# A change to a kernel

A Trainium2 kernel in Tile for eight cores. Each change is traced through the code before it is run; then its result is given, and at the end why.

## The inputs

From the reference program:

~~~python
kernel_name = 'mk_sandwich_d1_jaxref_r4_9d0476'
~~~

The reference program's inputs, by name, type and shape, before any split over the cores:

~~~text
L0_attn_x: bfloat16 [4, 1024, 256]
L0_attn_W_dq: bfloat16 [64, 256]
L0_attn_W_uq: bfloat16 [256, 64]
L0_attn_W_dkv: bfloat16 [64, 256]
L0_attn_W_uk: bfloat16 [256, 64]
L0_attn_W_uv: bfloat16 [256, 64]
L0_attn_W_o: bfloat16 [256, 256]
L0_ffn_Wg: bfloat16 [256, 8]
L0_ffn_gamma: bfloat16 [8, 256]
L0_ffn_beta: bfloat16 [8, 256]
L0_ffn_W1: bfloat16 [8, 256, 1024]
L0_ffn_b1: bfloat16 [8, 1024]
L0_ffn_W2: bfloat16 [8, 1024, 256]
L0_ffn_b2: bfloat16 [8, 256]
~~~

## The kernel

This version passes the check below.

~~~python
import numpy as np
import ml_dtypes
import concourse.bass as bass
from concourse import mybir
F32 = mybir.dt.float32
BF16 = mybir.dt.bfloat16
F16 = mybir.dt.float16
ALU = mybir.AluOpType
ACTF = mybir.ActivationFunctionType
AX = mybir.AxisListType
def input_shard_spec():
    return {"L0_attn_x": (("core_a", "core_b"), None, None)}
def kernel(tc, ins, outs):
    nc = tc.nc
    out = outs[0]
    x = ins["L0_attn_x"]
    NE, D, FF = 8, 256, 1024
    C = 112
    p_idx = np.arange(128)
    ident_np = np.eye(128, dtype=np.float32).astype(ml_dtypes.bfloat16)
    blk_np = np.repeat((p_idx[:, None] // 16 == np.arange(8)[None, :])[:, :, None], 128, axis=2)
    blk_np = blk_np.reshape(128, 1024).astype(np.float16)
    dm = np.zeros((2, 128, 64), np.float32)
    for hh in range(2):
        dm[hh] = np.where(p_idx[:, None] <= 2 * np.arange(64)[None, :] + hh, 0.0, -60000.0)
    dm_np = dm.astype(np.float16)
    tri_np = (p_idx[:, None] < p_idx[None, :]).astype(np.float32)
    pack_np = np.concatenate(
        [tri_np, np.ones((128, 128)), np.tile(np.arange(1, C + 1)[None, :], (128, 1))],
        axis=1,
    ).astype(ml_dtypes.bfloat16)
    dmq_np = np.zeros((2, 128, 1792), np.float32)
    for hh in range(2):
        dmq_np[hh] = np.where(np.arange(1792)[None, :] - 768 <= 2 * p_idx[:, None] + hh, 0.0, -1e30)
    dmq_d = nc.inline_tensor(dmq_np.astype(ml_dtypes.bfloat16), name="c_dmq")
    id_d = nc.inline_tensor(ident_np, name="c_id")
    pack_d = nc.inline_tensor(pack_np, name="c_pack")
    blk_d = nc.inline_tensor(blk_np, name="c_blk")
    dm_d = nc.inline_tensor(dm_np, name="c_dm")
    half = nc.sync.partition_id() % 2
    half_pe = nc.tensor.partition_id() % 2
    with tc.block(schedule_with_timeline_sim=True):
        with (
            tc.sbuf_pool(name="const", bufs=1) as cp,
            tc.sbuf_pool(name="work", bufs=2) as wp,
            tc.sbuf_pool(name="prob", bufs=4) as pp,
            tc.psum_pool(name="ps_s", bufs=2) as ps_s,
            tc.psum_pool(name="ps_o", bufs=1) as ps_o,
            tc.psum_pool(name="ps_m", bufs=3) as ps_m,
        ):
            x_sb = cp.tile([128, 8, 256], BF16, name="x_sb")
            x_own = cp.tile([128, 4, 256], BF16, name="x_own")
            xv = x[0].rearrange("(t p) c -> p t c", p=128)
            nc.sync.dma_start(out=x_sb[:, 0:2, :], in_=xv[:, 0:2, :])
            wdq = cp.tile([64, 256], BF16, name="wdq")
            wdkv = cp.tile([64, 256], BF16, name="wdkv")
            wuq = cp.tile([128, 2, 64], BF16, name="wuq")
            wuk = cp.tile([128, 2, 64], BF16, name="wuk")
            wuv = cp.tile([128, 2, 64], BF16, name="wuv")
            wo = cp.tile([128, 2, 256], BF16, name="wo")
            ident_t = cp.tile([128, 128], BF16, name="ident")
            ident = ident_t[:]
            pack = cp.tile([128, 256 + C], BF16, name="pack")
            tri = pack[:, 0:128]
            ones = pack[:, 128:256]
            iota1 = pack[:, 256 : 256 + C]
            nc.scalar.dma_start(out=ident, in_=id_d[:])
            nc.scalar.dma_start(out=wdkv[:], in_=ins["L0_attn_W_dkv"][:])
            nc.sync.dma_start(out=wdq[:], in_=ins["L0_attn_W_dq"][:])
            nc.scalar.dma_start(out=wuq[:], in_=ins["L0_attn_W_uq"][:].rearrange("(a p) l -> p a l", p=128))
            nc.sync.dma_start(out=wuk[:], in_=ins["L0_attn_W_uk"][:].rearrange("(a p) l -> p a l", p=128))
            blk = cp.tile([128, 8, 128], F16, name="blk")
            nc.scalar.dma_start(out=blk[:], in_=blk_d[:].rearrange("p (i q) -> p i q", i=8))
            nc.sync.dma_start(out=x_sb[:, 2:4, :], in_=xv[:, 2:4, :])
            dmask = cp.tile([128, 64], F16, name="dmask")
            nc.sync.dma_start(out=dmask[:], in_=dm_d[bass.ds(half, 1), :, :].squeeze(0))
            nc.scalar.dma_start(out=wuv[:], in_=ins["L0_attn_W_uv"][:].rearrange("(a p) l -> p a l", p=128))
            nc.scalar.dma_start(out=wo[:], in_=ins["L0_attn_W_o"][:].rearrange("(a p) l -> p a l", p=128))
            nc.sync.dma_start(out=x_sb[:, 4:8, :], in_=xv[:, 4:8, :])
            xo = x[0].rearrange("(j p h) c -> h p j c", p=128, h=2)
            nc.sync.dma_start(out=x_own[:], in_=xo[bass.ds(half, 1), :, :, :].squeeze(0))
            nc.sync.dma_start(out=pack[:], in_=pack_d[:])
            nhalf = cp.tile([128, 8], F32, name="nhalf")
            nc.gpsimd.memset(nhalf[:], -0.5)
            warm = cp.tile([128, 1], F32, name="warm")
            nc.scalar.activation(warm[:], nhalf[:, 0:1], ACTF.Exp)
            wg = cp.tile([128, 2, 8], BF16, name="wg")
            nc.sync.dma_start(out=wg[:], in_=ins["L0_ffn_Wg"][:].rearrange("(a p) e -> p a e", p=128))
            vecs = cp.tile([128, 128], BF16, name="vecs")
            nc.gpsimd.memset(vecs[:], 0.0)
            nc.sync.dma_start(out=vecs[0:16, :], in_=ins["L0_ffn_gamma"][:].rearrange("e (a p) -> (e a) p", p=128))
            nc.sync.dma_start(out=vecs[16:32, :], in_=ins["L0_ffn_beta"][:].rearrange("e (a p) -> (e a) p", p=128))
            nc.sync.dma_start(out=vecs[32:96, :], in_=ins["L0_ffn_b1"][:].rearrange("e (a p) -> (e a) p", p=128))
            nc.sync.dma_start(out=vecs[96:112, :], in_=ins["L0_ffn_b2"][:].rearrange("e (a p) -> (e a) p", p=128))
            w1 = cp.tile([128, NE, 2, FF], BF16, name="w1")
            w2 = cp.tile([128, NE, 8, D], BF16, name="w2")
            for e in range(NE):
                nc.sync.dma_start(out=w1[:, e], in_=ins["L0_ffn_W1"][e].rearrange("(a p) f -> p a f", p=128))
                nc.sync.dma_start(out=w2[:, e], in_=ins["L0_ffn_W2"][e].rearrange("(a p) d -> p a d", p=128))
            ident16 = cp.tile([128, 128], F16, name="ident16")
            nc.scalar.copy(ident16[:], ident)
            v_aug = cp.tile([128, 8, 16, 17], BF16, name="v_aug")
            nc.gpsimd.memset(v_aug[:, :, :, 16:17], 1.0)
            def rpow(dst, src, eps):
                n = src.shape[-1]
                t = wp.tile([128, 8], F32, name="rp_t")
                nc.vector.tensor_scalar(t[:, 0:n], src, eps, None, ALU.add)
                nc.gpsimd.tensor_tensor(dst, t[:, 0:n], nhalf[:, 0:n], ALU.pow)
            wT = cp.tile([128, 2, 128], BF16, name="wT")
            pw = ps_m.tile([128, 2, 128], BF16, tag="m")
            for a in range(2):
                nc.tensor.transpose(pw[:, a, 0:64], wdq[:, a * 128 : (a + 1) * 128], ident[0:64, 0:64])
                nc.tensor.transpose(pw[:, a, 64:128], wdkv[:, a * 128 : (a + 1) * 128], ident[0:64, 0:64])
            nc.scalar.copy(wT[:], pw[:])
            wuqT = cp.tile([64, 2, 128], BF16, name="wuqT")
            pu = ps_m.tile([64, 2, 128], BF16, tag="m")
            for a in range(2):
                nc.tensor.transpose(pu[:, a, :], wuq[:, a, :], ident)
            nc.scalar.copy(wuqT[:], pu[:])
            z16 = cp.tile([64, 64], F16, name="z16")
            pz = ps_m.tile([64, 64], F32, tag="m")
            for a in range(2):
                nc.tensor.matmul(pz[:], lhsT=wuq[:, a, :], rhs=wuk[:, a, :], start=(a == 0), stop=(a == 1))
            nc.scalar.copy(z16[:], pz[:])
            mk = cp.tile([64, 256], F16, name="mk")
            pm = ps_m.tile([64, 256], F32, tag="m")
            nc.tensor.matmul(pm[:], lhsT=z16[:], rhs=wdq[:], start=True, stop=True)
            nc.scalar.copy(mk[:], pm[:])
            woT = cp.tile([128, 2, 256], BF16, name="woT")
            veff = cp.tile([64, 256], F16, name="veff")
            def prep_veff():
                pwo = ps_m.tile([128, 2, 256], BF16, tag="m")
                for a in range(2):
                    for b in range(2):
                        nc.tensor.transpose(pwo[:, a, b * 128 : (b + 1) * 128], wo[:, b, a * 128 : (a + 1) * 128], ident)
                nc.scalar.copy(woT[:], pwo[:])
                pv = ps_m.tile([64, 256], F32, tag="m")
                for a in range(2):
                    nc.tensor.matmul(pv[:], lhsT=wuv[:, a, :], rhs=woT[:, a, :], start=(a == 0), stop=(a == 1))
                nc.scalar.copy(veff[:], pv[:])
            vecT = cp.tile([128, 112], F32, name="vecT")
            b1T = cp.tile([128, 64], BF16, name="b1T")
            nb1 = cp.tile([128, 64], F32, name="nb1")
            def prep_vecs():
                pvt = ps_m.tile([128, 128], BF16, tag="m")
                nc.tensor.transpose(pvt[:], vecs[:], ident)
                nc.vector.tensor_copy(vecT[:], pvt[:, 0:112])
                nc.vector.tensor_copy(b1T[:], pvt[:, 32:96])
                nc.gpsimd.tensor_scalar(nb1[:], vecT[:, 32:96], -1.0, 0.0, ALU.mult, ALU.add)
            kT = cp.tile([128, 2, 1024], F16, name="kT")
            qm_all = cp.tile([128, 4, 2, 8, 128], F16, name="qm_all")
            def prep(j):
                on_act = nc.scalar.copy
                on_dve = nc.vector.tensor_copy
                early = on_act if j < 2 else on_dve
                h = wp.tile([128, 2, 256], F16, name="h")
                mv = wp.tile([128, 2, 2], F32, name="mv")
                rs = wp.tile([128, 2], F32, name="rs")
                for u in range(2):
                    st = wp.tile([128, 6], F32, name="st")
                    nc.vector.bn_stats(out=st[:], in_=x_sb[:, 2 * j + u, :])
                    nc.vector.bn_aggr(out=mv[:, u, :], in_=st[:])
                rpow(rs[:], mv[:, :, 1], 1e-5)
                if j == 0:
                    for u in range(2):
                        nc.vector.tensor_scalar(
                            h[:, u, :], x_sb[:, 2 * j + u, :], mv[:, u, 0:1], rs[:, u : u + 1], ALU.subtract, ALU.mult
                        )
                else:
                    nmr = wp.tile([128, 2], F32, name="nmr")
                    nc.vector.scalar_tensor_tensor(nmr[:], mv[:, :, 0], -1.0, rs[:], ALU.mult, ALU.mult)
                    for u in range(2):
                        nc.gpsimd.tensor_scalar(
                            h[:, u, :], x_sb[:, 2 * j + u, :], rs[:, u : u + 1], nmr[:, u : u + 1], ALU.mult, ALU.add
                        )
                ph = ps_m.tile([128, 2, 256], F16, tag="m")
                for u in range(2):
                    for a in range(2):
                        nc.tensor.transpose(
                            ph[:, a, u * 128 : (u + 1) * 128], h[:, u, a * 128 : (a + 1) * 128], ident16[:]
                        )
                hT = wp.tile([128, 2, 256], F16, name="hT")
                on_dve(hT[:], ph[:])
                pc = ps_m.tile([64, 256], F32, tag="m")
                for a in range(2):
                    nc.tensor.matmul(pc[:], lhsT=wT[:, a, 64:128], rhs=hT[:, a, :], start=(a == 0), stop=(a == 1))
                pa = ps_m.tile([64, 128], F32, tag="m")
                for a in range(2):
                    own = hT[:, a, :].rearrange("p (q h) -> p q h", h=2)[:, :, bass.ds(half_pe, 1)]
                    nc.tensor.matmul(
                        pa[:], lhsT=wT[:, a, 0:64], rhs=own.rearrange("p q h -> p (q h)"), start=(a == 0), stop=(a == 1)
                    )
                ca = wp.tile([64, 256], F16, name="ca")
                on_dve(ca[:], pc[:])
                aq = wp.tile([64, 128], F16, name="aq")
                early(aq[:], pa[:])
                pq = ps_m.tile([128, 2, 128], F32, tag="m")
                for g in range(2):
                    nc.tensor.matmul(pq[:, g, :], lhsT=wuqT[:, g, :], rhs=aq[:], start=True, stop=True)
                pk = ps_m.tile([128, 2, 256], F32, tag="m")
                for g in range(2):
                    nc.tensor.matmul(pk[:, g, :], lhsT=mk[:, g * 128 : (g + 1) * 128], rhs=ca[:], start=True, stop=True)
                qT = wp.tile([128, 2, 128], F16, name="qT")
                on_dve(qT[:], pq[:])
                early(kT[:, 0, j * 256 : (j + 1) * 256], pk[:, 0, :])
                qm = qm_all[:, j]
                for g in range(2):
                    eng = nc.gpsimd if (j > 1 or (j == 1 and g == 1)) else nc.vector
                    eng.tensor_tensor(
                        qm[:, g], qT[:, g, :].unsqueeze(1).to_broadcast([128, 8, 128]), blk[:], ALU.mult
                    )
                    if g == 0:
                        early(kT[:, 1, j * 256 : (j + 1) * 256], pk[:, 1, :])
                if j == 0:
                    prep_veff()
                pvv = ps_m.tile([128, 2, 256], F32, tag="m")
                for u in range(2):
                    nc.tensor.matmul(pvv[:, u, :], lhsT=ca[:, u * 128 : (u + 1) * 128], rhs=veff[:], start=True, stop=True)
                on_act(v_aug[:, 2 * j : 2 * j + 2, :, 0:16], pvv[:].rearrange("p u (h d) -> p u h d", d=16))
            pend = [cp.tile([128, 16, 128], BF16, name=f"pend{i}") for i in range(2)]
            def attention(j, hook=None):
                qm = qm_all[:, j]
                o = ps_o.tile([128, 16, 17], F32, name="o")
                first = [True]
                chunks = [(kb, g) for kb in range(2 * j + 1) for g in range(2)] + [(2 * j + 1, None)]
                def scores(kb, g):
                    s = ps_s.tile([128, 2, 512], F32, name="s")
                    end = g is None
                    masked = kb >= 2 * j
                    for n in range(2):
                        gg = n if end else g
                        rhs = qm[:, gg, :, 64:128] if end else qm[:, gg, 4 * n : 4 * n + 4, :]
                        nc.tensor.matmul(
                            s[:, n, :],
                            lhsT=kT[:, gg, kb * 128 : (kb + 1) * 128],
                            rhs=rhs,
                            start=True,
                            stop=not masked,
                        )
                        if masked:
                            nh = 8 if end else 4
                            dst = s[:, n, :].rearrange("p (i q) -> p i q", i=nh)[:, :, 0:64]
                            nc.tensor.matmul(
                                dst,
                                lhsT=ident16[:],
                                rhs=dmask[:].unsqueeze(1).to_broadcast([128, nh, 64]),
                                start=False,
                                stop=True,
                            )
                    if not end:
                        p = pp.tile([128, 8, 128], BF16, name="p")
                        nc.scalar.activation(
                            p[:], s[:].rearrange("p a (i q) -> p (a i) q", q=128), ACTF.Exp, scale=0.25
                        )
                    else:
                        p = pend[j % 2]
                        nc.scalar.activation(
                            p[:, :, 64:128], s[:].rearrange("p a (i q) -> p (a i) q", q=64), ACTF.Exp, scale=0.25
                        )
                    return p
                def pvmm(kb, g, p, last):
                    heads = range(16) if g is None else range(8 * g, 8 * g + 8)
                    for n, hd in enumerate(heads):
                        nc.tensor.matmul(
                            o[:, hd, :],
                            lhsT=p[:, n, :],
                            rhs=v_aug[:, kb, hd, :],
                            start=first[0],
                            stop=last,
                            skip_group_check=True,
                        )
                        first[0] = False
                prev = None
                for c in chunks:
                    p = scores(*c)
                    if prev is not None:
                        pvmm(*prev, False)
                    if hook is not None:
                        hook()
                    prev = (*c, p)
                pvmm(*prev, True)
                return o
            x1 = cp.tile([128, 4, 256], F32, name="x1")
            sh = cp.tile([128, 4], F32, name="sh")
            xf = cp.tile([128, 4, 256], F32, name="xf")
            xh = cp.tile([128, 4, 256], F16, name="xh")
            cw16 = cp.tile([128, 4, 8], F16, name="cw16")
            mask = cp.tile([128, 4, 8], BF16, name="mask")
            oh = cp.tile([128, 4, NE, C], BF16, name="oh")
            iota8 = cp.tile([128, 8], F32, name="iota8")
            nc.gpsimd.iota(iota8[:], pattern=[[1, 8]], base=0, channel_multiplier=0, allow_small_or_imprecise_dtypes=True)
            rl_all = cp.tile([128, 4, 16], F32, name="rl_all")
            pos_all = cp.tile([128, 4, 8], BF16, name="pos_all")
            etile = cp.tile([128, 1], F32, name="etile")
            nc.gpsimd.memset(etile[:], float(np.e))
            def at(t, j):
                return t[:, j] if isinstance(j, int) else t[:, bass.ds(j, 1)].squeeze(1)
            def post(j, o, fb=None):
                x1j, shj, xoj = at(x1, j), at(sh, j).unsqueeze(1), at(x_own, j)
                if fb is None:
                    rl, xfj, xhj, cwj = rl_all[:, j, :], xf[:, j, :], xh[:, j, :], cw16[:, j, :]
                else:
                    rl, xfj, xhj, cwj = fb
                nc.vector.reciprocal(rl, o[:, :, 16])
                y = wp.tile([128, 16, 16], F32, name="y")
                nc.vector.tensor_tensor(y[:], o[:, :, 0:16], rl.unsqueeze(2).to_broadcast([128, 16, 16]), ALU.mult)
                yf = y[:].rearrange("p h d -> p (h d)")
                st = wp.tile([128, 6], F32, name="st2")
                mv = wp.tile([128, 2], F32, name="mv2")
                rs = wp.tile([128, 1], F32, name="rs2")
                nc.vector.bn_stats(out=st[:], in_=yf)
                nc.vector.bn_aggr(out=mv[:], in_=st[:])
                rpow(rs[:], mv[:, 1:2], 1e-5)
                nc.vector.scalar_tensor_tensor(x1j, yf, rs[:, 0:1], xoj, ALU.mult, ALU.add)
                nc.gpsimd.tensor_tensor(shj, mv[:, 0:1], rs[:], ALU.mult)
                st1 = wp.tile([128, 6], F32, name="st3")
                mv1 = wp.tile([128, 2], F32, name="mv3")
                r1 = wp.tile([128, 1], F32, name="r1")
                nc.vector.bn_stats(out=st1[:], in_=x1j)
                nc.vector.bn_aggr(out=mv1[:], in_=st1[:])
                rpow(r1[:], mv1[:, 1:2], 1e-5)
                nc.vector.tensor_scalar(xfj, x1j, mv1[:, 0:1], r1[:, 0:1], ALU.subtract, ALU.mult)
                vx = wp.tile([128, 1], F32, name="vx")
                nc.vector.tensor_scalar(vx[:], r1[:], r1[:, 0:1], mv1[:, 1:2], ALU.mult, ALU.mult)
                rh = wp.tile([128, 1], F32, name="rh")
                rpow(rh[:], vx[:], 1e-6)
                rinv = wp.tile([128, 1], F32, name="rinv")
                nc.vector.reciprocal(rinv[:], rh[:])
                nc.vector.tensor_scalar(xhj, xfj, rh[:, 0:1], None, ALU.mult)
                px = ps_m.tile([128, 2, 128], F16, tag="m")
                for a in range(2):
                    nc.tensor.transpose(px[:, a, :], xhj[:, a * 128 : (a + 1) * 128], ident16[:])
                xhT = wp.tile([128, 2, 128], F16, name="xhT")
                nc.vector.tensor_copy(xhT[:], px[:])
                pg = ps_m.tile([128, 8], F32, tag="m")
                for a in range(2):
                    nc.tensor.matmul(pg[:], lhsT=xhT[:, a, :], rhs=wg[:, a, :], start=(a == 0), stop=(a == 1))
                top = wp.tile([128, 8], F32, name="top")
                nc.vector.max(out=top[:], in_=pg[:])
                ix = wp.tile([128, 8], mybir.dt.uint32, name="ix")
                nc.vector.max_index(out=ix[:], in_max=top[:], in_values=pg[:])
                ixf = wp.tile([128, 2], F32, name="ixf")
                nc.vector.tensor_copy(ixf[:], ix[:, 0:2])
                dlt = wp.tile([128, 1], F32, name="dlt")
                nc.vector.tensor_scalar(dlt[:], top[:, 1:2], top[:, 0:1], rinv[:, 0:1], ALU.subtract, ALU.mult)
                ex = wp.tile([128, 1], F32, name="ex")
                nc.gpsimd.tensor_tensor(ex[:], etile[:], dlt[:], ALU.pow)
                wts = wp.tile([128, 2], F32, name="wts")
                nc.vector.tensor_scalar(wts[:, 1:2], ex[:], 1.0, None, ALU.add)
                nc.vector.reciprocal(wts[:, 0:1], wts[:, 1:2])
                nc.vector.tensor_tensor(wts[:, 1:2], ex[:], wts[:, 0:1], ALU.mult)
                c1 = wp.tile([128, 8], F32, name="c1")
                nc.vector.tensor_scalar(c1[:], iota8[:], ixf[:, 0:1], wts[:, 0:1], ALU.is_equal, ALU.mult)
                c2 = wp.tile([128, 8], F32, name="c2")
                nc.vector.tensor_scalar(c2[:], iota8[:], ixf[:, 1:2], wts[:, 1:2], ALU.is_equal, ALU.mult)
                nc.vector.tensor_tensor(cwj, c1[:], c2[:], ALU.add)
                if fb is not None:
                    return
                nc.vector.tensor_scalar(mask[:, j, :], cw16[:, j, :], 0.0, None, ALU.is_gt)
                pr = ps_m.tile([128, 8], F32, tag="m")
                nc.tensor.matmul(pr[:], lhsT=tri, rhs=mask[:, j, :], start=True, stop=(j % 2 == 0))
                if j % 2 == 1:
                    nc.tensor.matmul(pr[:], lhsT=ones, rhs=mask[:, j - 1, :], start=False, stop=True)
                pos = pos_all[:, j, :]
                nc.vector.scalar_tensor_tensor(pos, pr[:], 1.0, mask[:, j, :], ALU.add, ALU.mult)
                nc.vector.tensor_tensor(
                    oh[:, j],
                    iota1.unsqueeze(1).to_broadcast([128, NE, C]),
                    pos.unsqueeze(2).to_broadcast([128, NE, C]),
                    ALU.is_equal,
                )
            b2p = cp.tile([8, 256], F16, name="b2p")
            def prep_b2():
                pb = ps_m.tile([128, 2, 8], F32, tag="m")
                for e in range(NE):
                    for a in range(2):
                        for f in range(8):
                            nc.tensor.matmul(
                                pb[:, a, e : e + 1],
                                lhsT=w2[:, e, f, a * 128 : (a + 1) * 128],
                                rhs=b1T[:, 8 * e + f : 8 * e + f + 1],
                                start=(f == 0),
                                stop=(f == 7),
                            )
                bt = wp.tile([128, 2, 8], F16, name="bt")
                nc.vector.tensor_tensor(bt[:], pb[:], vecT[:, 96:112].rearrange("p (e a) -> p a e", a=2), ALU.add)
                pbt = ps_m.tile([8, 256], F16, tag="m")
                for a in range(2):
                    nc.tensor.transpose(pbt[:, a * 128 : (a + 1) * 128], bt[:, a, :], ident16[:])
                nc.vector.tensor_copy(b2p[:], pbt[:])
            acc = cp.tile([128, 4, 256], F32, name="acc")
            outb = cp.tile([128, 4, 256], BF16, name="outb")
            def ffn(j0, late):
                tiles = (j0, j0 + 1)
                def evac_copy(dst, src):
                    if late:
                        nc.scalar.copy(dst, src)
                    else:
                        nc.vector.tensor_copy(dst, src)
                xn = wp.tile([128, 2, NE, C], BF16, name="xn", bufs=1)
                for a in range(2):
                    for hf in range(2):
                        px = ps_m.tile([128, 4, C], F32, tag="m")
                        for n, j in enumerate(tiles):
                            nc.tensor.matmul(
                                px[:],
                                lhsT=xh[:, j, a * 128 : (a + 1) * 128],
                                rhs=oh[:, j, 4 * hf : 4 * hf + 4, :],
                                start=(n == 0),
                                stop=(n == 1),
                            )
                        for i in range(4):
                            e = 4 * hf + i
                            ga = vecT[:, 2 * e + a : 2 * e + a + 1]
                            be = vecT[:, 16 + 2 * e + a : 17 + 2 * e + a]
                            if late and i % 2:
                                nc.scalar.activation(xn[:, a, e, :], px[:, i, :], ACTF.Identity, bias=be, scale=ga)
                            else:
                                nc.vector.tensor_scalar(xn[:, a, e, :], px[:, i, :], ga, be, ALU.mult, ALU.add)
                        yield
                oht = wp.tile([128, 2, NE, 128], BF16, name="oht", bufs=1)
                cwT = wp.tile([8, 2, 128], F16, name="cwT")
                pws = ps_m.tile([128, 8], F32, tag="m")
                for e in range(NE):
                    for n, j in enumerate(tiles):
                        nc.tensor.matmul(
                            pws[0:C, e : e + 1], lhsT=oh[:, j, e, :], rhs=cw16[:, j, e : e + 1], start=(n == 0), stop=(n == 1)
                        )
                wsl = wp.tile([128, 8], F32, name="wsl")
                nc.vector.tensor_copy(wsl[0:C, :], pws[0:C, :])
                for n, j in enumerate(tiles):
                    pt = ps_m.tile([128, NE, 128], BF16, tag="m")
                    for e in range(NE):
                        nc.tensor.transpose(pt[0:C, e, :], oh[:, j, e, :], ident)
                    evac_copy(oht[0:C, n], pt[0:C])
                    pct = ps_m.tile([8, 128], F16, tag="m")
                    nc.tensor.transpose(pct[:], cw16[:, j, :], ident16[:])
                    evac_copy(cwT[:, n, :], pct[:])
                    yield
                eo = wp.tile([128, NE, 256], BF16, name="eo", bufs=1)
                for e in range(NE):
                    hT = wp.tile([128, 8, C], BF16, name="hT_ffn")
                    for hf in range(2):
                        if late:
                            pht = ps_s.tile([128, 2, 512], F32, name="s")
                            ph = pht[:, 0, 0 : 4 * C].rearrange("p (f c) -> p f c", c=C)
                        else:
                            pht = ps_m.tile([128, 4, C], F32, tag="m")
                            ph = pht[:]
                        for i in range(4):
                            f = 4 * hf + i
                            for a in range(2):
                                nc.tensor.matmul(
                                    ph[:, i, :],
                                    lhsT=w1[:, e, a, f * 128 : (f + 1) * 128],
                                    rhs=xn[:, a, e, :],
                                    start=(a == 0),
                                    stop=(a == 1),
                                )
                        nc.vector.tensor_tensor(
                            hT[:, 4 * hf : 4 * hf + 4, :],
                            ph,
                            nb1[:, 8 * e + 4 * hf : 8 * e + 4 * hf + 4].unsqueeze(2).to_broadcast([128, 4, C]),
                            ALU.max,
                        )
                        yield
                    po = ps_m.tile([128, 256], F32, tag="m")
                    for f in range(8):
                        nc.tensor.matmul(
                            po[0:C, :], lhsT=hT[:, f, :], rhs=w2[:, e, f, :], start=(f == 0), stop=(f == 7)
                        )
                    if late:
                        nc.scalar.activation(eo[0:C, e, :], po[0:C, :], ACTF.Copy, scale=wsl[0:C, e : e + 1])
                    else:
                        nc.vector.tensor_scalar(eo[0:C, e, :], po[0:C, :], wsl[0:C, e : e + 1], None, ALU.mult)
                    yield
                for n, j in enumerate(tiles):
                    py = ps_m.tile([128, 256], F32, tag="m")
                    nc.tensor.matmul(py[:], lhsT=cwT[:, n, :], rhs=b2p[:], start=True, stop=False)
                    for e in range(NE):
                        nc.tensor.matmul(
                            py[:], lhsT=oht[0:C, n, e, :], rhs=eo[0:C, e, :], start=False, stop=(e == NE - 1)
                        )
                    nc.vector.tensor_tensor(acc[:, j, :], py[:], xf[:, j, :], ALU.add)
                    yield
            LO, HI = 2.0**-100, 2.0**110
            flag = cp.tile([128, 1], mybir.dt.int32, name="flag")
            acc_fb = cp.tile([128, 2, 256], F32, name="acc_fb")
            def guard():
                ok = wp.tile([128, 96], BF16, name="ok", bufs=1)
                t = wp.tile([128, 64], F32, name="ok_t", bufs=1)
                rl = rl_all[:].rearrange("p j h -> p (j h)")
                nc.vector.tensor_scalar(t[:], rl, 1.0 / HI, None, ALU.is_ge)
                nc.vector.scalar_tensor_tensor(ok[:, 0:64], rl, 1.0 / LO, t[:], ALU.is_le, ALU.mult)
                nc.vector.tensor_scalar(
                    ok[:, 64:96], pos_all[:].rearrange("p j e -> p (j e)"), float(C), None, ALU.is_le
                )
                red = wp.tile([128, 1], BF16, name="ok_red", bufs=1)
                nc.vector.tensor_reduce(red[:], ok[:], AX.X, ALU.min)
                pf = ps_m.tile([128, 1], F32, tag="m")
                nc.tensor.matmul(pf[:], lhsT=ones, rhs=red[:], start=True, stop=True)
                nc.vector.tensor_scalar(flag[:], pf[:], 127.5, None, ALU.is_lt)
                return nc.values_load(flag[0:1, 0:1], min_val=0, max_val=1)
            def fallback():
                dmq = oh[:, 0:2].rearrange("p j e c -> p (j e c)")
                nc.sync.dma_start(out=dmq, in_=dmq_d[bass.ds(half, 1), :, :].squeeze(0))
                sm = x_sb[:].rearrange("p t c -> p (t c)").bitcast(F32)
                p = blk[:].rearrange("p i q -> p (i q)").bitcast(BF16)
                hTf = pend[0][:].rearrange("p (f b) c -> p f (b c)", b=2)[:, :, 0:128]
                qf = qm_all[:].rearrange("p j g i q -> p (j g i) q")
                oS = wp.tile([128, 16, 17], F32, name="oS", bufs=1)
                with tc.For_i(0, 4, 1) as j:
                    with tc.For_i(0, 8, 1) as i:
                        for g in range(2):
                            s = ps_s.tile([128, 1024], F32, name="s")
                            for c0 in (0, 512):
                                nc.tensor.matmul(
                                    s[:, c0 : c0 + 512],
                                    lhsT=qf[:, bass.ds(j * 16 + (g * 8 + i), 1), :].squeeze(1),
                                    rhs=kT[:, g, c0 : c0 + 512],
                                    start=True,
                                    stop=True,
                                )
                            nc.vector.tensor_tensor(sm, s[:], dmq[:, bass.ds(768 - j * 256, 1024)], ALU.add)
                            mx = wp.tile([128, 1], F32, name="mx_fb")
                            nc.vector.tensor_reduce(mx[:], sm, AX.X, ALU.max)
                            nmx = wp.tile([128, 1], F32, name="nmx_fb")
                            nc.vector.tensor_scalar(nmx[:], mx[:], -0.25, None, ALU.mult)
                            nc.scalar.activation(p, sm, ACTF.Exp, bias=nmx[:, 0:1], scale=0.25)
                            ppt = ps_m.tile([128, 8, 128], BF16, tag="m")
                            for b in range(8):
                                nc.tensor.transpose(ppt[:, b, :], p[:, b * 128 : (b + 1) * 128], ident)
                            pT = pp.tile([128, 8, 128], BF16, name="p")
                            nc.vector.tensor_copy(pT[:], ppt[:])
                            oh_ps = ps_m.tile([128, 17], F32, tag="m")
                            for b in range(8):
                                nc.tensor.matmul(
                                    oh_ps[:],
                                    lhsT=pT[:, b, :],
                                    rhs=v_aug[:, b, bass.ds(g * 8 + i, 1), :].squeeze(1),
                                    start=(b == 0),
                                    stop=(b == 7),
                                )
                            nc.vector.tensor_copy(oS[:, bass.ds(g * 8 + i, 1), :].squeeze(1), oh_ps[:])
                    rl = wp.tile([128, 16], F32, name="rl_fb")
                    xff = wp.tile([128, 256], F32, name="fin")
                    xhf = wp.tile([128, 256], F16, name="xh_fb")
                    cwb = wp.tile([128, 8], F16, name="cw_fb")
                    post(j, oS, (rl[:], xff[:], xhf[:], cwb[:]))
                    cwf = wp.tile([128, 8], F32, name="cwf_fb", bufs=1)
                    nc.vector.tensor_copy(cwf[:], cwb[:])
                    pct = ps_m.tile([8, 128], F16, tag="m")
                    nc.tensor.transpose(pct[:], cwb[:], ident16[:])
                    ct = wp.tile([8, 128], F16, name="ct_fb")
                    nc.vector.tensor_copy(ct[:], pct[:])
                    py = ps_m.tile([128, 256], F32, tag="m")
                    nc.tensor.matmul(py[:], lhsT=ct[:], rhs=b2p[:], start=True, stop=True)
                    nc.vector.tensor_tensor(at(acc, j), py[:], xff[:], ALU.add)
                    px = ps_m.tile([128, 2, 128], F16, tag="m")
                    for a in range(2):
                        nc.tensor.transpose(px[:, a, :], xhf[:, a * 128 : (a + 1) * 128], ident16[:])
                    xhT = wp.tile([128, 2, 128], F16, name="xhT")
                    nc.vector.tensor_copy(xhT[:], px[:])
                    with tc.For_i(0, NE, 1) as e:
                        xnf = wp.tile([128, 2, 128], BF16, name="xnf")
                        for a in range(2):
                            ga = vecT[:, bass.ds(2 * e + a, 1)]
                            be = vecT[:, bass.ds(16 + 2 * e + a, 1)]
                            nc.vector.tensor_scalar(xnf[:, a, :], xhT[:, a, :], ga, be, ALU.mult, ALU.add)
                        w1e = w1[:].rearrange("p e a f -> p (e a) f")
                        w2e = w2[:].rearrange("p e f d -> p (e f) d")
                        for f in range(8):
                            ph = ps_m.tile([128, 128], F32, tag="m")
                            for a in range(2):
                                nc.tensor.matmul(
                                    ph[:],
                                    lhsT=w1e[:, bass.ds(2 * e + a, 1), f * 128 : (f + 1) * 128].squeeze(1),
                                    rhs=xnf[:, a, :],
                                    start=(a == 0),
                                    stop=(a == 1),
                                )
                            nc.vector.tensor_scalar(hTf[:, f, :], ph[:], nb1[:, bass.ds(8 * e + f, 1)], None, ALU.max)
                        po = ps_m.tile([128, 256], F32, tag="m")
                        for f in range(8):
                            nc.tensor.matmul(
                                po[:],
                                lhsT=hTf[:, f, :],
                                rhs=w2e[:, bass.ds(8 * e + f, 1), :].squeeze(1),
                                start=(f == 0),
                                stop=(f == 7),
                            )
                        nc.vector.scalar_tensor_tensor(
                            at(acc, j), po[:], cwf[:, bass.ds(e, 1)], at(acc, j), ALU.mult, ALU.add
                        )
                nc.vector.tensor_copy(acc_fb[:], acc[:, 2:4, :])
            def final(j):
                if j >= 2:
                    nc.vector.copy_predicated(
                        out=acc[:, j, :], mask=flag[:].to_broadcast([128, 256]), data=acc_fb[:, j - 2, :]
                    )
                st = wp.tile([128, 6], F32, name="st4")
                mv = wp.tile([128, 2], F32, name="mv4")
                rs = wp.tile([128, 1], F32, name="rs4")
                nc.vector.bn_stats(out=st[:], in_=acc[:, j, :])
                nc.vector.bn_aggr(out=mv[:], in_=st[:])
                rpow(rs[:], mv[:, 1:2], 1e-5)
                t = wp.tile([128, 256], F32, name="fin")
                nc.vector.scalar_tensor_tensor(t[:], acc[:, j, :], rs[:, 0:1], x1[:, j, :], ALU.mult, ALU.add)
                cst = wp.tile([128, 1], F32, name="cst")
                nc.vector.scalar_tensor_tensor(cst[:], mv[:, 0:1], rs[:, 0:1], sh[:, j : j + 1], ALU.mult, ALU.add)
                nc.vector.tensor_scalar(outb[:, j, :], t[:], cst[:, 0:1], None, ALU.subtract)
            ev_tiles = {}
            def exchange(j, n):
                every = cp.tile([128, 8, n * 256], BF16, name=f"every{j}")
                with tc.collective(replica_groups=[list(range(8))], shared_outs=[every[:]], sems=1) as cc:
                    (recv,) = cc.sems
                    cc.remote_dma_broadcast_einops(
                        every[:],
                        outb[:, j : j + n, :].rearrange("p j c -> p (j c)"),
                        remote_sem=recv,
                        repeat="R p f -> S p R f",
                    )
                    cc.wait_inc(recv, 16, acquire=[every[:]])
                ev = every[:].rearrange("p (b h) c -> p b (h c)", h=2)
                ov = out.rearrange("b (j p h) c -> j p b (h c)", p=128, h=2)
                eng = nc.sync if j % 2 == 0 else nc.scalar
                eng.dma_start(out=ov[j], in_=ev)
            prep(0)
            for t in pend:
                nc.gpsimd.memset(t[:, :, 0:64], 0.0)
            prep(1)
            o = attention(0)
            prep(2)
            post(0, o)
            o = attention(1)
            prep(3)
            prep_vecs()
            post(1, o)
            bg = ffn(0, False)
            cnt = [0]
            def hook():
                cnt[0] += 1
                if cnt[0] > 3:
                    for _ in range(2 if cnt[0] % 2 else 1):
                        next(bg, None)
            o2 = attention(2, hook)
            post(2, o2)
            prep_b2()
            o3 = attention(3, hook)
            post(3, o3)
            bad = guard()
            nc.gpsimd.memset(acc_fb[:], 0.0)
            for _ in bg:
                pass
            with tc.If(bad):
                fallback()
            final(0)
            final(1)
            exchange(0, 1)
            exchange(1, 1)
            for _ in ffn(2, True):
                pass
            final(2)
            exchange(2, 1)
            final(3)
            exchange(3, 1)
~~~

## The check

Each version is built for the chip and then run in the instruction-level simulator with its race detector on. The run must end, and the outputs must be finite and agree with the reference within bounds. A version can fail by a data race, a semaphore race, a deadlock, NaN or inf, wrong values, a read of memory that it has not written, or a refusal by the build. The simulator fills memory that was never written with NaN and refuses most reads of bytes that still belong to an earlier tile. Tile gives a tile its slot at its first write; tiles of one tag take their slots in the order in which the code first writes them, while other ready work may be reordered; a deadlock over slots is found when the kernel is built.

## Change 1, to the kernel above

~~~diff
--- before.py
+++ after.py
@@ -1,3 +1,4 @@
+import itertools
 import numpy as np
 import ml_dtypes
 import concourse.bass as bass
@@ -140,12 +141,14 @@
                 nc.scalar.copy(veff[:], pv[:])
             vecT = cp.tile([128, 112], F32, name="vecT")
             b1T = cp.tile([128, 64], BF16, name="b1T")
+            gbT = cp.tile([128, 2, 2, 8], F32, name="gbT")
             nb1 = cp.tile([128, 64], F32, name="nb1")
             def prep_vecs():
                 pvt = ps_m.tile([128, 128], BF16, tag="m")
                 nc.tensor.transpose(pvt[:], vecs[:], ident)
                 nc.vector.tensor_copy(vecT[:], pvt[:, 0:112])
                 nc.vector.tensor_copy(b1T[:], pvt[:, 32:96])
+                nc.gpsimd.tensor_copy(gbT[:], vecT[:, 0:32].rearrange("p (n e a) -> p n a e", n=2, a=2))
                 nc.gpsimd.tensor_scalar(nb1[:], vecT[:, 32:96], -1.0, 0.0, ALU.mult, ALU.add)
             kT = cp.tile([128, 2, 1024], F16, name="kT")
             qm_all = cp.tile([128, 4, 2, 8, 128], F16, name="qm_all")
@@ -382,12 +385,14 @@
                                 start=(f == 0),
                                 stop=(f == 7),
                             )
+                    yield
                 bt = wp.tile([128, 2, 8], F16, name="bt")
                 nc.vector.tensor_tensor(bt[:], pb[:], vecT[:, 96:112].rearrange("p (e a) -> p a e", a=2), ALU.add)
                 pbt = ps_m.tile([8, 256], F16, tag="m")
                 for a in range(2):
                     nc.tensor.transpose(pbt[:, a * 128 : (a + 1) * 128], bt[:, a, :], ident16[:])
                 nc.vector.tensor_copy(b2p[:], pbt[:])
+                yield
             acc = cp.tile([128, 4, 256], F32, name="acc")
             outb = cp.tile([128, 4, 256], BF16, name="outb")
             def ffn(j0, late):
@@ -398,8 +403,8 @@
                     else:
                         nc.vector.tensor_copy(dst, src)
                 xn = wp.tile([128, 2, NE, C], BF16, name="xn", bufs=1)
-                for a in range(2):
-                    for hf in range(2):
+                for hf in range(2):
+                    for a in range(2):
                         px = ps_m.tile([128, 4, C], F32, tag="m")
                         for n, j in enumerate(tiles):
                             nc.tensor.matmul(
@@ -409,14 +414,20 @@
                                 start=(n == 0),
                                 stop=(n == 1),
                             )
-                        for i in range(4):
-                            e = 4 * hf + i
-                            ga = vecT[:, 2 * e + a : 2 * e + a + 1]
-                            be = vecT[:, 16 + 2 * e + a : 17 + 2 * e + a]
-                            if late and i % 2:
+                        if late and hf == 1:
+                            for i in range(4):
+                                e = 4 * hf + i
+                                ga = vecT[:, 2 * e + a : 2 * e + a + 1]
+                                be = vecT[:, 16 + 2 * e + a : 17 + 2 * e + a]
                                 nc.scalar.activation(xn[:, a, e, :], px[:, i, :], ACTF.Identity, bias=be, scale=ga)
-                            else:
-                                nc.vector.tensor_scalar(xn[:, a, e, :], px[:, i, :], ga, be, ALU.mult, ALU.add)
+                        else:
+                            gb = [
+                                gbT[:, n, a, 4 * hf : 4 * hf + 4].unsqueeze(2).to_broadcast([128, 4, C])
+                                for n in range(2)
+                            ]
+                            xg = wp.tile([128, 4, C], F32, name="xg")
+                            nc.vector.tensor_tensor(xg[:], px[:], gb[0], ALU.mult)
+                            nc.gpsimd.tensor_tensor(xn[:, a, 4 * hf : 4 * hf + 4, :], xg[:], gb[1], ALU.add)
                         yield
                 oht = wp.tile([128, 2, NE, 128], BF16, name="oht", bufs=1)
                 cwT = wp.tile([8, 2, 128], F16, name="cwT")
@@ -631,34 +642,36 @@
             prep(1)
             o = attention(0)
             prep(2)
+            prep(3)
             post(0, o)
             o = attention(1)
-            prep(3)
             prep_vecs()
             post(1, o)
-            bg = ffn(0, False)
+            nc.gpsimd.memset(acc_fb[:], 0.0)
+            bg = itertools.chain(prep_b2(), ffn(0, False))
             cnt = [0]
             def hook():
                 cnt[0] += 1
-                if cnt[0] > 3:
-                    for _ in range(2 if cnt[0] % 2 else 1):
-                        next(bg, None)
+                for _ in range(2):
+                    next(bg, None)
             o2 = attention(2, hook)
             post(2, o2)
-            prep_b2()
             o3 = attention(3, hook)
-            post(3, o3)
-            bad = guard()
-            nc.gpsimd.memset(acc_fb[:], 0.0)
+            with tc.high_priority():
+                post(3, o3)
+                bad = guard()
             for _ in bg:
                 pass
+            late = ffn(2, True)
+            for _ in range(5):
+                next(late)
             with tc.If(bad):
                 fallback()
             final(0)
             final(1)
             exchange(0, 1)
             exchange(1, 1)
-            for _ in ffn(2, True):
+            for _ in late:
                 pass
             final(2)
             exchange(2, 1)
~~~

### Trace

1. Hunks in order.
   - `import itertools` is added.
   - `gbT` [128,2,2,8] F32 is added in `const`, filled by `nc.gpsimd.tensor_copy` in `prep_vecs`.
   - `prep_b2` becomes a generator: one `yield` in the `e` loop, one at its end. It touches `pb` and `pbt` in tag `m`, and `b2p`.
   - `ffn`'s first loop swaps `a` and `hf`. It adds tag `xg` [128,4,112] F32 in `work`, with a multiply on Vector and an add on GpSimd. The ScalarE path stays for late, `hf == 1`.
   - `prep(3)` moves ahead of `post(0)`, and the memset of `acc_fb` ahead of attention(2).
   - `bg` chains `prep_b2()` and `ffn(0, False)`; the hook always takes two steps.
   - `post(3)` and `guard()` run under `tc.high_priority()`.
   - Five steps of `ffn(2, True)` move ahead of `tc.If(bad)`.

2. Does `gbT` hold the right numbers? `vecT[:, 0:32].rearrange("p (n e a) -> p n a e", n=2, a=2)` gives e=8, so column 16n+2e+a lands at [n,a,e]. The old code read `2 * e + a` for gamma and `16 + 2 * e + a` for beta. For e=5, a=1 these are columns 11 and 27, now at gbT[0,1,5] and gbT[1,1,5]. The copy follows `nc.vector.tensor_copy(vecT[:], pvt[:, 0:112])`, a traced write of the same tile, and both operands are SBUF, so GpSimd may touch them. `prep_vecs()` is called before `bg` exists, so all 32 columns are written before `ffn` reads them.

3. Are the two new elementwise instructions legal? `nc.vector.tensor_tensor(xg[:], px[:], gb[0], ALU.mult)` has one PSUM input and one SBUF input; the Trainium skill's PSUM page allows one PSUM tensor input on VectorE. `gb[0]` is [128,4] broadcast to [128,4,112], matching `px`. The GpSimd add reads `xg` and `gb[1]` and writes `xn`, all SBUF, so the ban on GpSimd in PSUM is respected. The product stays F32 until the add writes BF16, so the arithmetic is gamma*x+beta as before.

4. Is all of `xn` written after the loop swap? The trips (hf,a) are (0,0), (0,1), (1,0), (1,1), each writing experts 4hf..4hf+3 of row a. In the late call, hf=0 takes the broadcast path and hf=1 takes four activations. All 16 [128,112] pieces get a writer, and the first w1 matmul comes after the fourth yield. `xg` is consumed by the add within its own step, so two slots suffice.

5. Could `prep_b2` as a generator stay unfinished, or hold a slot in a cycle? Its yields number 8+1=9. `ffn` yields 4+2+24+2=32, so the chain has 41. attention(2) has 2*5+1=11 chunks, so 22 steps; attention(3) has 2*7+1=15, so 30. The total of 52 exceeds 41. Step 1 writes `pb` for e=0, step 8 for e=7, and step 9 does `bt`, `pbt` and `b2p`, all by chunk 5 of attention(2). The tenth `next` enters `ffn`, and the first read of `b2p`, in `py`, is about thirty steps later.
   While `pb` is held, the hooks between its yields trace only attention, which uses `ps_s` and `ps_o`. `pbt` is the next `m` tile, and two other slots exist. `pb`'s matmuls need `w2` and `b1T`, neither of which waits on a later `m` tile. No cycle forms.

6. Do the interleaved `pb` matmuls lose partial sums? Each column runs f=0..7 contiguously before the next starts, with `start=(f == 0)`. The PSUM page says a start clears the bits of the bank, not the data. Finished columns need no more adding, and the yield falls after both `a` columns of an expert. Attention writes other banks. The sums survive.

7. Where does post(2) fall? After 22 steps, 13 of them in `ffn`: 4 for `xn`, 2 for `oht`, 7 in the expert loop, stopping after expert 2's first half. At that point `hT`, `xn`, `oht`, `cwT`, `wsl` and `eo` are live in SBUF. `post` uses none of those tags and no `m` tile is held across the yield. `xf[:, 0]`, `cw16[:, 0]` and `oh[:, 0:2]` come from post(0) and post(1), both traced before `bg` runs.

8. Does moving `prep(3)` starve anything? It reads `x_sb[:, 6:8]`, which the DMA of `xv[:, 4:8, :]` writes, and its `m` tiles do not depend on `post(0)`. It writes `kT` columns 768:1024, `qm_all[:, 3]` and `v_aug[:, 6:8]`, none read by attention(1), which stops at kb=3. The early memset of `acc_fb` still precedes the copy inside `fallback` and the `copy_predicated` in `final`.

9. Can `high_priority` disturb slots? `post(3)` and `guard` need `o3`, hence all of attention(3). Their `m` tiles still come after every `bg` tile in code order, and `bg` ended at step 41 without needing `post(3)`. Preferring these instructions adds no dependency. The body of `high_priority` is not printed.

10. Which late tiles cross the If, and does `fallback` damage them? Four steps write `xn`; the fifth writes `wsl`, `oht[0:C, 0]` and `cwT[:, 0, :]`, then yields. `xn` and `oht` have bufs=1, but `ffn(0)` is exhausted, so its readers can release the slots. `pws`, `pt` and `pct` are evacuated before the yield, so no PSUM slot is held over the If.
    `fallback` overwrites `oh[:, 0:2]` through `dmq`, while the late call reads `oh[:, 2:4]`. `x_sb`, `blk`, `pend[0]` and `oS` are not late operands. Its `post` gets `fb`, so `rl`, `xf`, `xh` and `cw16` are spared, and it returns before `mask` and `pos_all`. Its tags (`xnf`, `xhT`, `ct_fb`, `cwf_fb`) differ from the live ones. `acc[:, 2:4]` is copied to `acc_fb` before the late `py` add overwrites it.

11. Is anything about the If circular? The five late steps read `oh[:, 3]` and `xh[:, 3]`, products of `post(3)`, and `bad` needs `post(3)` too. Neither waits on the If. The sixth step, after exchange(1), resumes at n=1 and fills `oht[0:C, 1]` and `cwT[:, 1, :]` before any `py` reads them.

12. Space: `const` adds up to about 158400 bytes, `work` about 33700 and `prob` 8192, near 200300 per partition. The change adds 128 + 2*1792 = 3712, giving about 204000 against about 212,800. About 8 KiB remains.

13. Weighing: no fault was found. The riskiest new access is `xn`, `oht`, `cwT` and `wsl` living across `with tc.If(bad)`. The call `post(j, oS, (rl[:], xff[:], xhf[:], cwb[:]))` and the disjoint tags close it. What remains is the unprinted behaviour of `high_priority` and of scheduling around the If. The forecast is a pass.

Verdict before the run: it passes the check (chance of passing: 86 in 100).

### Result

The version passed the check.

## Why change 1 passed

A near version read memory that it had not written, or went out of bounds:

~~~text
concourse.bass_interp.WorkerFailure: Worker process crashed during simulation: 1 (exit code 1), 2 (exit code 1), 3 (exit code 1), 4 (exit code 1), 5 (exit code 1), 6 (exit code 1), 7 (exit code 1), 8 (exit code 1)
Worker 1 raised RuntimeError: Attempt to read data for sbuf tensor b2p_221 (id: 51) accessed memory that's uninitialized
(The other workers' errors are in this exception's `raised`, and on stderr.)
~~~

From that version to this one:

~~~diff
--- before.py
+++ after.py
@@ -1,2 +1,3 @@
+import itertools
 import numpy as np
 import ml_dtypes
@@ -385,4 +386,5 @@
                                 stop=(f == 7),
                             )
+                    yield
                 bt = wp.tile([128, 2, 8], F16, name="bt")
                 nc.vector.tensor_tensor(bt[:], pb[:], vecT[:, 96:112].rearrange("p (e a) -> p a e", a=2), ALU.add)
@@ -391,4 +393,5 @@
                     nc.tensor.transpose(pbt[:, a * 128 : (a + 1) * 128], bt[:, a, :], ident16[:])
                 nc.vector.tensor_copy(b2p[:], pbt[:])
+                yield
             acc = cp.tile([128, 4, 256], F32, name="acc")
             outb = cp.tile([128, 4, 256], BF16, name="outb")
@@ -646,15 +649,13 @@
             post(1, o)
             nc.gpsimd.memset(acc_fb[:], 0.0)
-            bg = ffn(0, False)
+            bg = itertools.chain(prep_b2(), ffn(0, False))
             cnt = [0]
             def hook():
                 cnt[0] += 1
-                if cnt[0] > 3:
-                    for _ in range(2 if cnt[0] % 2 else 1):
-                        next(bg, None)
+                for _ in range(2):
+                    next(bg, None)
             o2 = attention(2, hook)
             post(2, o2)
             o3 = attention(3, hook)
-            prep_b2()
             with tc.high_priority():
                 post(3, o3)
~~~

The easiest break is the order between the write of `b2p` and its first reader, `nc.tensor.matmul(py[:], lhsT=cwT[:, n, :], rhs=b2p[:], start=True, stop=False)`. The line that keeps it right is `bg = itertools.chain(prep_b2(), ffn(0, False))`. With the two `yield`s, `prep_b2` takes 9 steps, at two per hook, so `nc.vector.tensor_copy(b2p[:], pbt[:])` is written by chunk 5 of attention(2). `py` first comes in `ffn`'s step 31, the chain's step 40, in chunk 20.

The near version had a plain `prep_b2()` after `o3 = attention(3, hook)`, and `bg = ffn(0, False)`. Its hook, gated by `cnt[0] > 3`, takes 12 single and 11 double steps over the 26 chunks: 34, against 32 yields. Step 31 falls in chunk 24, so both `py` groups were written before `prep_b2` was. No earlier write of `b2p` existed for Tile to order the read after. The message names exactly that tensor: `b2p_221` "accessed memory that's uninitialized".

The starting kernel was safe because `prep_b2()` stood before `o3`, with only 12 steps taken. The deciding rule comes from the code and message: the writer must stand before the reader in code order.

The trace in hindsight. The forecast was right. Step 5 decided it: 9 yields, 41 steps in all, 52 offered, `b2p` written by chunk 5; the recount agrees.

Step 13 misplaces the risk: "The riskiest new access is `xn`, `oht`, `cwT` and `wsl`"; the near run failed on `b2p`, which step 5 had closed.

Step 12's "about 33700" for `work` is low: with each tile padded to 32 bytes it recounts to 34432. The total is then near 204700, still about 8 KiB below about 212,800.

Step 9 rested on the unprinted body of `high_priority`; the pass settles that doubt, for the simulator only. For the tiles crossing the If it settles only the path that the run took: the value of `bad` is not printed, so whether `fallback` ran is not shown, and step 10's argument for that arm rests on the code. No run on the chip is shown.

To carry over. When a producer moves into or out of a generator that hooks drain inside other loops, count the steps each hook takes and check that the producer's write is traced before the consumer's step.
